# A change to a kernel

A Trainium2 kernel in raw Bass. Each change is traced through the code before it is run; then its result is given, and at the end why.

## The inputs

From the reference program:

~~~python
kernel_name = 'mk_macaron_d2_jaxref_r8_6435d7'
~~~

The reference program's inputs, by name, type and shape:

~~~text
L0_attn_x: float32 [8, 256, 128]
L0_attn_Wq: float32 [4, 128, 128]
L0_attn_bq: float32 [4, 128]
L0_attn_Wk: float32 [4, 128, 128]
L0_attn_bk: float32 [4, 128]
L0_attn_Wv: float32 [4, 128, 128]
L0_attn_bv: float32 [4, 128]
L0_attn_Wo: float32 [4, 128, 128]
L0_attn_bo: float32 [4, 128]
L0_attn_ln1_s: float32 [4, 128]
L0_attn_ln1_b: float32 [4, 128]
L0_attn_W1: float32 [4, 128, 512]
L0_attn_b1: float32 [4, 512]
L0_attn_W2: float32 [4, 512, 128]
L0_attn_b2: float32 [4, 128]
L0_attn_ln2_s: float32 [4, 128]
L0_attn_ln2_b: float32 [4, 128]
L0_ffn_router_w: float32 [8, 128]
L0_ffn_experts_bias: float32 [8]
L0_ffn_w1: float32 [8, 128, 256]
L0_ffn_w3: float32 [8, 128, 256]
L0_ffn_w2: float32 [8, 256, 128]
L0_ffn_sw1: float32 [1, 128, 256]
L0_ffn_sw3: float32 [1, 128, 256]
L0_ffn_sw2: float32 [1, 256, 128]
L1_attn_W_attn: float32 [128, 384]
L1_attn_b_attn: float32 [384]
L1_attn_W_proj: float32 [128, 128]
L1_attn_b_proj: float32 [128]
L1_ffn_gate_w: float32 [8, 128]
L1_ffn_w1: float32 [8, 128, 512]
L1_ffn_w2: float32 [8, 512, 128]
~~~

## The kernel

This version passes the check below. Parts that the changes do not touch are left out, as marked.

~~~python
from contextlib import ExitStack
import concourse.bass as bass
from concourse import mybir
F32 = mybir.dt.float32
F32R = mybir.dt.float32r
BF16 = mybir.dt.bfloat16
U32 = mybir.dt.uint32
I32 = mybir.dt.int32
ALU = mybir.AluOpType
ACT = mybir.ActivationFunctionType
AX = mybir.AxisListType
P = 128
SEQS, SEQ = 8, 256
TOK = SEQS * SEQ
TB = 512
NTB = TOK // TB
TILES = TOK // P
TPB = TB // P
SPB = TB // SEQ
EXP = 8
# ... lines 21 to 28 left out
HEADS, HD = 16, 8
# ... lines 30 to 33 left out
HALF1 = SEQS // 2
UNITS1 = EXP * FT // 2
LAG1, RING1 = 2, 4
ALL0 = NTB * UNITS0
# ... lines 38 to 41 left out
COL = {n: k for k, n in enumerate(PAR_NAMES)}
# ... lines 43 to 51 left out
LN_FFN0, LN_FFN0B, LN_FFN1, LN_ATTN1, LN_FFN1B = range(5)
HALVED = (LN_FFN0, LN_FFN0B, LN_ATTN1)
# ... lines 54 to 63 left out
def a0_count(names, entry):
    def count(name, b):
        return entry + b * len(names) + names.index(name) + 1
# ... lines 67 to 75 left out
class Steps:
    def __init__(self, eng, sem):
        self.eng, self.sem, self.base, self.n = eng, sem, 0, 0
    def did(self, ins):
        self.n += 1
        ins.then_inc(self.sem, 1)
        return self.base + self.n
    def wait(self, mark=None):
        self.eng.wait_ge(self.sem, self.base + self.n if mark is None else mark)
# ... lines 85 to 96 left out
def macaron(nc, a, const, out):
    es = ExitStack()
    with es:
# ... lines 100 to 132 left out
        ln_v = sb("ln_v", [P, NTB, TPB])
        ln_r = sb("ln_r", [P, NTB, TPB])
        ln_t = sb("ln_t", [P, NTB, TPB])
# ... lines 136 to 151 left out
        lg = h1("lg", [P, TILES, EXP])
        mx = h1("mx", [P, TILES, 8])
        ix = h1("ix", [P, TILES, 8], U32)
        ixf = h1("ixf", [P, TILES, 2])
        pr = h1("pr", [P, 2, TILES])
        e21 = h1("e21", [P, TILES])
        oh1 = h1("oh1", [P, TILES, EXP])
        oh2 = h1("oh2", [P, TILES, EXP])
        cwc = h1("cwc", [P, EXP, TILES])
# ... lines 161 to 163 left out
        x_tok = fd("x_tok", [P, TILES, P])
# ... lines 165 to 186 left out
        xt_hi = fe("xt_hi", [P, TILES, P], F32R)
        xt_lo = fe("xt_lo", [P, TILES, P], F32R)
        ysc = Region(fe.at)("ysc", [P, 4, TPB, P])
# ... lines 190 to 197 left out
        oht = Region(oht_at)("oht", [P, 4, TPB, SEQ])
        scm = fe("scm", [P, TILES])
        sce = fe("sce", [P, TILES, EXP])
        scs = fe("scs", [P, TILES])
        scr = fe("scr", [P, TILES])
# ... lines 203 to 208 left out
        gcol = fe("gcol", [P, SEQS, EXP // 2])
        icol = fe("icol", [P, SEQS, EXP // 2])
# ... lines 211 to 217 left out
        bstm = aa("bstm", [P, 2, HG])
        stk = [aa("stk0", [P, 2, HG, TB], F32R), Region(oht_at)("stk1", [P, 2, HG, TB], F32R)]
        hm = aa("hm", [P, 2, TB], F32R)
        vT = aa("vT", [P, TB])
        vaug = [aa("vaug0", [P, TPB, HEADS, 32]), Region(hid_at)("vaug1", [P, TPB, HEADS, 32])]
        ex = aa("ex", [P, SPB, 3, 4, TB])
        smax = aa("smax", [P, 2, 2, 4, HG])
        mneg_r = aa("mneg_r", [P, 2, 2, 4, HG], F32R)
        mneg = aa("mneg", [P, 2, 2, 2, HEADS])
        mT = aa("mT", [2 * HEADS, TB], F32R)
        ot = aa("ot", [P, HG, SEQ])
        orec = aa("orec", [P, 2, HEADS])
        yo = aa("yo", [P, 2, TPB, P])
        yoT_hi = aa("yoT_hi", [P, TB], F32R)
        yoT_lo = aa("yoT_lo", [P, TB], F32R)
        cmask = aa("cmask", [P, TB], BF16)
        ft_ = Region(max(fe.at, aa.at))
        wa_raw = ft_("wa_raw", [P, 4 * P])
        rope = ft_("rope", [P, HG * P + 3])
        ps = es.enter_context(nc.psum_tensor("ps", [P, 8, TB], F32))
        OUT0 = (4, 5, 6, 7)
        LG_BANK, CW_BANK = OUT0[0], OUT0[3]
        cw_dram = nc.dram_tensor("cw_spread", [EXP, TOK], F32, kind="Internal").ap()
        def unit0(n):
            if n < SHARED0:
                return n // HT0, 0, n % HT0
            tb, k = divmod(n - SHARED0, EXP * HT0)
            return tb, 1 + k // HT0, k % HT0
        def last0(tb):
            return SHARED0 + (tb + 1) * EXP * HT0 - 1
        LAST0 = [last0(tb) for tb in range(NTB)]
# ... lines 249 to 255 stand in the diff
            half, k = divmod(g, UNITS1)
            return half, k // 2, k % 2
        XT_BANKS = (0, 1, 6, 7)
        OUT_BANK = (3, 3, 3, 7)
        TURN_BANK = (2, 2, 2, 6)
        A0_WO, A0_XC2, A0_VAR, A0_K, A0_Q, A0_V, A0_XC1 = range(7)
        A0_UP = (A0_XC1, 7, A0_K, A0_Q)
        def blk(t, tb):
            return t[:, tb * TB:(tb + 1) * TB] if isinstance(tb, int) else t[:, bass.ds(tb * TB, TB)]
        def at_(i):
            return slice(i, i + 1) if isinstance(i, int) else bass.ds(i, 1)
        x_loaded = [sem(f"x_loaded{t}") for t in range(NTB)]
        par_loaded = sem("par_loaded")
        w0_loaded = [sem(f"w0_loaded{e}") for e in range(3)]
        wb_loaded = sem("wb_loaded")
        a0_in = sem("a0_in")
        a0_matmul = [sem(f"a0_matmul{t}") for t in range(NTB)]
        a0_square = [sem(f"a0_square{t}") for t in range(NTB)]
        a0_scalar = [sem(f"a0_scalar{t}") for t in range(NTB)]
        a0_vector = [sem(f"a0_vector{t}") for t in range(NTB)]
        ident_ready, const_ready = sem("ident_ready"), sem("const_ready")
        pool_step, act_step, dve_step = sem("pool_step"), sem("act_step"), sem("dve_step")
        xT_ready = sem("xT_ready")
        par_ready, centre_ready = sem("par_ready"), sem("centre_ready")
        ln_in = sem("ln_in")
        xc_ready, sq_ready = sem("xc_ready"), sem("sq_ready")
        var_ready, rs_ready = sem("var_ready"), sem("rs_ready")
        y_done = sem("y_done")
        log_done = sem("log_done")
        lxc_ready, lsq_ready, lxc_copied = sem("lxc_ready"), sem("lsq_ready"), sem("lxc_copied")
        lvar_ready, root_ready, spread_ready = sem("lvar_ready"), sem("root_ready"), sem("spread_ready")
# ... lines 287 to 302 left out
        sc_ready, sub_done, sce_done, prb_ready = sem("sc_ready"), sem("sub_done"), sem("sce_done"), sem("prb_ready")
        pT_ready, top_ready, gi_ps = sem("pT_ready"), sem("top_ready"), sem("gi_ps")
# ... lines 305 to 323 left out
        def _(sp):
            xf = a["L0_attn_x"].rearrange("s t d -> (s t) d")
            for t in range(NTB):
                sp.dma_start(x_tok[:, t * TPB:(t + 1) * TPB, :],
# ... lines 328 to 332 left out
            for k, name in enumerate(PAR_NAMES):
# ... lines 334 to 387 left out
            sp.wait_ge(z_ready, NTB * LN_FFN0B + NTB)
# ... lines 389 to 399 left out
            for s in range(SEQS):
                w = slice(s % SPB * SEQ, (s % SPB + 1) * SEQ)
# ... lines 402 to 409 left out
            for t in range(NTB):
                sp.wait_ge(out_copied, t + 1)
                sp.dma_start(of[t * TB:(t + 1) * TB, :].rearrange("(q p) d -> p q d", p=P),
                             z[:, t * TB:(t + 1) * TB].rearrange("p (q d) -> p q d", q=TPB)).then_inc(out_stored, 16)
# ... lines 414 to 416 left out
        def _(pe):
            def norm_parts(u0, src, busy=()):
                o = NTB * TABLED.index(u0 // NTB)
                def xc(tb):
                    pe.wait_ge(ln_in, u0 + tb + 1)
                    for t, what, value in busy:
                        if t == tb:
                            pe.wait_ge(what, value)
                    pe.matmul(ps[:, BANK_XC + tb, :], centre[:], src(tb), start=True, stop=True).then_inc(xc_ready, 1)
                def var(tb):
                    pe.wait_ge(sq_ready, o + tb + 1)
                    if tb >= 2:
                        pe.wait_ge(log_done, o + tb - 1)
                    pe.matmul(ps[:, BANK_VAR + tb % 2, :], mean_w[:], ln_sq[:, tb, :],
                              start=True, stop=True).then_inc(var_ready, 1)
                def rest(made=0):
                    if made == 0:
                        xc(0)
                        made = 1
                    for tb in range(made, NTB):
                        xc(tb)
                        var(tb - made)
                    for tb in range(NTB - made, NTB):
                        var(tb)
                return xc, rest
            def layer_norm(u0, src, busy=()):
                norm_parts(u0, src, busy)[1]()
            def ln_centre(n, tb):
                pe.wait_ge(ln_in, NTB * n + tb + 1)
                pe.matmul(ps[:, LN_BANK[n][tb], :], centre[:], blk(xr, tb), start=True, stop=True).then_inc(lxc_ready, 1)
# ... lines 447 to 453 stand in the diff
                pe.wait_ge(root_ready, later(n, tb))
                pe.wait_ge(lxc_copied, later(n, tb))
                for q in range(TPB):
                    ins = pe.matmul(ps[:, LN_BANK[n][tb], q * P:(q + 1) * P], ln_r[:, tb, q:q + 1].broadcast_to([P, P]), ident[:],
                                    start=True, stop=True)
                ins.then_inc(spread_ready, 1)
            def scores(n, tb):
                pe.wait_ge(lxc_copied, later(n, tb))
                for t in range(tb * TPB, (tb + 1) * TPB):
                    ins = pe.matmul(ps[:, SC1, t * EXP:(t + 1) * EXP], z[:, t * P:(t + 1) * P],
                                    par[:, COL_GW:COL_GW + EXP], start=True, stop=True)
                if tb == NTB - 1:
                    ins.then_inc(sc_ready, 1)
            def ffn0(call, ln):
                u0, U = NTB * ln, call * ALL0
                def logits(tb):
                    pe.wait_ge(z_ready, u0 + tb + 1)
                    for t in range(tb * TPB, (tb + 1) * TPB):
                        ins = pe.matmul(ps[:, LG_BANK, t * EXP:(t + 1) * EXP], z[:, t * P:(t + 1) * P],
                                        par[:, COL_RW:COL_RW + EXP], start=True, stop=True)
                    if tb == NTB - 1:
                        ins.then_inc(lg_ready, 1)
                def weights():
                    pe.wait_ge(cw_ready, call + 1)
                    pe.transpose(ps[:, CW_BANK, 0:P], cwc[:].rearrange("p e t -> p (e t)"), ident[:]).then_inc(cwT_ps, 1)
                def up(n):
                    tb, e, j = unit0(n)
                    if n >= 2:
                        pe.wait_ge(prod_done, U + n - 1)
                    if call == 0 and j == 0 and (e > 0 or n == 0) and tb == 0:
                        if e <= 4:
                            pe.wait_ge(w0_split, e + 1)
                        else:
                            pe.wait_ge(w0_low, e - 4)
                    for b, c in ((0, 0), (2, H0)):
                        w = slice(c + j * P, c + (j + 1) * P)
                        ins = mm3(pe, ps[:, b + n % 2, :], w0_hi[:, e, w], w0_lo[:, e, w], blk(z_hi, tb), blk(z_lo, tb))
                    ins.then_inc(gu_ready, 1)
                def down(n):
                    tb, e, j = unit0(n)
                    pe.wait_ge(flo_done, U + n + 1)
                    if n == SHARED0 - HT0:
                        pe.wait_ge(cwT_ready, call + 1)
                    w = slice(2 * H0 + j * P, 2 * H0 + (j + 1) * P)
                    mm3(pe, ps[:, OUT0[tb], :], w0_hi[:, e, w], w0_lo[:, e, w], fh[:, n % RING0, :], fl[:, n % RING0, :],
                        start=(e == 0 and j == 0), stop=(e == EXP and j == HT0 - 1)).then_inc(w2_done, 1)
                if call == 1:
                    for tb in range(NTB - 1):
                        ln_spread(ln, tb)
                    ln_variance(ln, NTB - 1)
                    pe.wait_ge(z_ready, u0 + 1)
                    up(0)
                    ln_spread(ln, NTB - 1)
                    logits(0)
                else:
                    logits(0)
                    up(0)
                for tb in range(1, NTB):
                    logits(tb)
                for n in range(1, ALL0):
# ... lines 514 to 536 stand in the diff
                pe.wait_ge(wb_loaded, 16 * (5 + NBLK))
                pe.wait_ge(a0_in, NTB)
                def centred(t, bank, n, b):
                    if b < 0:
                        pe.wait_ge(a0_in, t + 1)
                        src = blk(xr, t)
                    else:
                        pe.wait_ge(a0_vector[t], V0(f"res{n}", b))
                        src = blk(res, t)
                    pe.matmul(ps[:, bank, :], centre[:], src, start=True, stop=True).then_inc(a0_matmul[t], 1)
                def variance(t, bank, n, b):
                    pe.wait_ge(a0_scalar[t], S0(f"sq{n}", b))
                    pe.matmul(ps[:, bank, :], mean_w[:], ln_sq[:, t, :], start=True, stop=True).then_inc(a0_matmul[t], 1)
                def qkv(t, b, n):
                    w = wb[:, b, (1, 0, 2)[n] * P:(1, 0, 2)[n] * P + P]
                    pe.matmul(ps[:, (A0_K, A0_Q, A0_V)[n], :], w, blk(z, t), start=True, stop=True).then_inc(a0_matmul[t], 1)
                def project(t, b):
                    pe.wait_ge(a0_vector[t], V0("V1", b))
                    pe.matmul(ps[:, A0_WO, :], wb[:, b, 3 * P:4 * P], dn[:, t % 2, :], start=True, stop=True).then_inc(a0_matmul[t], 1)
                def up(t, bank, b, k):
                    pe.wait_ge(a0_vector[t], V0("z1", b))
                    pe.matmul(ps[:, bank, :], wb[:, b, (4 + k) * P:(5 + k) * P], blk(z, t),
                              start=True, stop=True).then_inc(a0_matmul[t], 1)
                def down(t, b, k):
                    pe.wait_ge(a0_scalar[t], S0(f"g{k}", b))
                    w = slice(4 * P + F1 + k * P, 4 * P + F1 + (k + 1) * P)
                    pe.matmul(ps[:, A0_WO, :], wb[:, b, w], hid[:, k, :],
                              start=(k == 0), stop=(k == FT - 1)).then_inc(a0_matmul[t], 1)
                for period in range(PERIODS):
                    (ta, ba), rb, rc, rd = a0_roles(period)
# ... lines 567 to 609 left out
                for tb in range(NTB - 1):
                    ln_centre(LN_FFN0B, tb)
                for tb in range(NTB - 1):
                    ln_variance(LN_FFN0B, tb)
                for t in range(NTB):
                    pe.wait_ge(a0_vector[t], V0("z2", NBLK - 1))
                ln_centre(LN_FFN0B, NTB - 1)
# ... lines 617 to 621 left out
            def attn1_weights():
                pe.wait_ge(wqkT_done, 1)
                for n, bank in enumerate((X1[1], Y1[0])):
# ... lines 625 to 629 left out
            def ffn1(call, ln):
                u0 = NTB * ln
                n0, G0, E0 = call * SEQS, call * 2 * UNITS1, call * 2 * EXP
                for tb in range(NTB):
                    pe.wait_ge(lxc_copied, later(ln, tb))
                    for q in range(TPB):
                        ins = pe.transpose(ps[:, XT1[tb], q * P:(q + 1) * P], z[:, tb * TB + q * P:tb * TB + (q + 1) * P], ident[:])
                    ins.then_inc(xt_ps, 1)
                pe.wait_ge(prb_ready, call + 1)
                for half in range(2):
                    ins = pe.transpose(ps[0:SEQS * EXP, PT1, half * P:(half + 1) * P],
# ... lines 641 to 643 left out
                for n, t in enumerate((gates, gidx_f)):
                    ins = pe.transpose(ps[:, GI1, n * 64:(n + 1) * 64], t[:].rearrange("r d k -> r (d k)"), ident[0:64, 0:64])
                ins.then_inc(gi_ps, 1)
# ... lines 647 to 665 left out
                def up(g):
                    half, e, p = unit1(g)
                    if e == 0 and p == 0:
                        pe.wait_ge(xg_done, n0 + (half + 1) * HALF1)
# ... lines 670 to 673 left out
                    x = slice(e * TB + half * SEQ, e * TB + (half + 1) * SEQ)
                    for f in range(2):
                        w = slice((2 * p + f) * P, (2 * p + f + 1) * P)
# ... lines 677 to 691 left out
                def outputs(n):
                    pe.wait_ge(ye_done, E0 + (n // HALF1 + 1) * EXP)
# ... lines 694 to 697 left out
                    for q in range(TPB):
                        ins = pe.transpose(ps[:, X1[n % 2], q * P:(q + 1) * P], yt[:, n, q * P:(q + 1) * P], ident[:])
                    ins.then_inc(yT_ps, 1)
                def scatter(n):
# ... lines 702 to 706 left out
                    for q in range(TPB):
                        ins = pe.matmul(ps[:, Y1[tb % 2], s * SEQ:(s + 1) * SEQ], ysc[:, n % 4, q, :], oht[:, n % 4, q, :],
                                        start=(q == 0), stop=(q == TPB - 1))
# ... lines 710 to 718 left out
                for g in range(2 * UNITS1):
# ... lines 720 to 723 left out
                    if half == 0:
                        if k in (1, 2):
                            indices(HALF1 + k - 1)
                        if k in (4, 7, 10, 13):
                            gather(HALF1 + (k - 4) // 3)
                        if k in (4, 7):
                            indices(HALF1 + 2 + (k - 4) // 3)
# ... lines 731 to 741 left out
                scatter(HALF1 - 1)
                for n in range(HALF1, SEQS):
                    outputs(n)
                    if n > HALF1:
                        scatter(n - 1)
                scatter(SEQS - 1)
            def attn1():
                u0 = NTB * LN_ATTN1
                z0 = NTB * HALVED.index(LN_ATTN1)
# ... lines 751 to 754 left out
                def project_in(tb, quad):
                    bank = 4 * quad
                    for k in range(4 * quad, 4 * quad + 4):
                        hg, n = divmod(k, 2)
                        w = slice(hg * P, (hg + 1) * P)
                        mm3(pe, ps[:, bank + k % 4, :], wst_hi[:, n, w], wst_lo[:, n, w], blk(z_hi, tb), blk(z_lo, tb)).then_inc(qk_ready, 1)
                def products(out, s, a_, b_, lo_a, lo_b, width, hgs, stop):
                    for k, hg in enumerate(hgs):
# ... lines 763 to 790 left out
                def outputs(s, hgs):
                    for hg in hgs:
                        for g in range(4):
                            h = 4 * hg + g
                            lo = hg % 2 * SEQ
                            rows = slice(32 * g, 32 * g + 32)
# ... lines 797 to 812 left out
                def values_turned(tb):
                    pe.wait_ge(vT_done, tb + 1)
                    for q in range(TPB):
                        ins = pe.transpose(ps[:, 1, q * P:(q + 1) * P], vT[:, q * P:(q + 1) * P], ident[:])
                    ins.then_inc(vt_ready, 1)
                def turn(tb):
                    pe.wait_ge(yo_done, SPB * (tb + 1))
                    for q in range(TPB):
# ... lines 821 to 830 left out
                for s in range(-1, SEQS + 1):
# ... lines 832 to 851 left out
                    if s >= 1:
                        if s == SEQS:
                            ln_variance(LN_FFN1B, 0)
                            ln_variance(LN_FFN1B, 1)
# ... lines 856 to 903 left out
                    if s == SEQS - 1:
                        ln_centre(LN_FFN1B, 0)
                        ln_centre(LN_FFN1B, 1)
                turn(NTB - 1)
                ln_centre(LN_FFN1B, 2)
                project_out(NTB - 1)
                scores(LN_FFN1B, 0)
                ln_variance(LN_FFN1B, 2)
                ln_centre(LN_FFN1B, NTB - 1)
                scores(LN_FFN1B, 1)
                scores(LN_FFN1B, 2)
                ln_variance(LN_FFN1B, NTB - 1)
                scores(LN_FFN1B, NTB - 1)
            pe.wait_ge(ident_ready, 1)
            for t in range(NTB):
                pe.wait_ge(x_loaded[t], 16)
                for q in range(TPB):
                    ins = pe.transpose(ps[:, XT_BANKS[t], q * P:(q + 1) * P], x_tok[:, t * TPB + q, :], ident[:])
# ... lines 922 to 931 left out
            ffn0(1, LN_FFN0B)
            ffn1(0, LN_FFN1)
            attn1()
            ffn1(1, LN_FFN1B)
            for t in range(NTB):
                pe.wait_ge(ln_in, NTB * (LN_FFN1B + 1) + t + 1)
                for q in range(TPB):
# ... lines 939 to 941 left out
        def _(act):
            own = Steps(act, act_step)
            def norm_parts(u0, which, halves=True):
                o = NTB * TABLED.index(u0 // NTB)
# ... lines 946 to 953 left out
                def high(tb):
                    act.wait_ge(y_done, NTB * HALVED.index(u0 // NTB) + tb + 1)
# ... lines 956 to 979 left out
            def ln_square(n, tb):
                act.wait_ge(lxc_ready, later(n, tb))
                act.activation(ln_sq[:, tb, :], ps[:, LN_BANK[n][tb], :], ACT.Square).then_inc(lsq_ready, 1)
            def ln_copy(n, tb):
                act.wait_ge(lxc_ready, later(n, tb))
                act.copy(blk(z, tb), ps[:, LN_BANK[n][tb], :]).then_inc(lxc_copied, 1)
            def ln_high(n, tb):
                act.wait_ge(y_done, NTB * HALVED.index(n) + tb + 1)
                act.copy(blk(z_hi, tb), blk(z, tb)).then_inc(zh_done, 1)
            def ffn0(call, ln):
                U, W = call * ALL0, call * (ALL0 - SHARED0)
                act.preload_act_table_set("silu_and_others")
                if call == 1:
                    ln_square(ln, NTB - 1)
                    ln_copy(ln, NTB - 1)
                    for tb in range(NTB - 1):
                        ln_high(ln, tb)
                def gate(n):
                    act.wait_ge(gu_ready, U + n + 1)
                    if n >= 2:
                        act.wait_ge(prod_done, U + n - 1)
                    act.activation(fs[:, n % 2, :], ps[:, n % 2, :], ACT.Silu).then_inc(silu_done, 1)
                def high(n):
                    if n < SHARED0:
                        act.wait_ge(prod_done, U + n + 1)
                    else:
                        act.wait_ge(weighed, W + n - SHARED0 + 1)
                    if n >= RING0:
                        act.wait_ge(w2_done, U + n - RING0 + 1)
                    act.copy(fh[:, n % RING0, :], fp[:, n % RING0, :]).then_inc(fhi_done, 1)
                def weigh_two():
                    act.wait_ge(e21_in, call + 1)
                    act.activation(e21[:], e21[:], ACT.Tanh, scale=0.5).then_inc(e21_ready, 1)
                def weights():
                    act.wait_ge(cwT_ps, call + 1)
                    act.copy(cwT[:], ps[:, CW_BANK, 0:P]).then_inc(cwT_ready, 1)
                def split_high(e):
                    act.wait_ge(w0_loaded[2], 16 * W0_LOADS[2])
                    act.copy(w0_hi[:, e, :], w0_raw[:, e, :]).then_inc(w0_hi_ready, 1)
                for n in range(ALL0):
                    gate(n)
                    if call == 1 and n == 0:
                        ln_high(ln, NTB - 1)
                    if n == 1:
# ... lines 1024 to 1040 stand in the diff
            def attn0():
                def column(name, b):
                    return par[:, COL[name] * NBLK + b:COL[name] * NBLK + b + 1]
                def square(t, bank, n, b):
                    act.wait_ge(a0_matmul[t], M0(f"xc{n}", b))
                    act.activation(ln_sq[:, t, :], ps[:, bank, :], ACT.Square).then_inc(a0_scalar[t], 1)
                def root(t, n, b):
                    act.wait_ge(a0_matmul[t], M0(f"var{n}", b))
                    which = 0 if b < 0 else 1
                    act.activation(ln_rs[:, t, :], ps[:, A0_VAR, :], ACT.Ln, bias=eps[:, which:which + 1]).then_inc(a0_scalar[t], 1)
                    act.wait_ge(a0_scalar[t], S0(f"ln{n}", b))
                    act.activation(ln_rs[:, t, :], ln_rs[:, t, :], ACT.Exp, scale=-0.5).then_inc(a0_scalar[t], 1)
                def features(t, b):
                    act.wait_ge(a0_matmul[t], M0("k", b))
                    act.activation(ek[:, t % 2, :], ps[:, A0_K, :], ACT.Exp, bias=column("bk", b)).then_inc(a0_scalar[t], 1)
                    act.wait_ge(a0_matmul[t], M0("q", b))
                    act.activation(eq[:, t % 2, :], ps[:, A0_Q, :], ACT.Exp, bias=column("bq", b)).then_inc(a0_scalar[t], 1)
                def inverse(t, b):
                    act.wait_ge(a0_vector[t], V0("dn1", b))
                    act.activation(zr[:, t % 2, :], dn[:, t % 2, :], ACT.Ln).then_inc(a0_scalar[t], 1)
                    act.wait_ge(a0_scalar[t], S0("ln_z", b))
                    act.activation(zr[:, t % 2, :], zr[:, t % 2, :], ACT.Exp, scale=-1.0).then_inc(a0_scalar[t], 1)
                def gelu1(t, b):
                    act.wait_ge(a0_matmul[t], M0("wo", b))
                    act.activation(a1[:, t % 2, :], ps[:, A0_WO, :], ACT.Gelu_apprx_tanh, scale=-1.0,
                                   bias=column("bo", b)).then_inc(a0_scalar[t], 1)
                def gelu2(t, b):
                    act.wait_ge(a0_scalar[t], S0("gelu1", b))
                    act.activation(a2[:, t % 2, :], a1[:, t % 2, :], ACT.Gelu_apprx_tanh).then_inc(a0_scalar[t], 1)
                def hidden(t, b, k):
# ... lines 1071 to 1110 left out
                for tb in range(NTB - 1):
                    ln_square(LN_FFN0B, tb)
                for tb in range(NTB - 1):
                    ln_copy(LN_FFN0B, tb)
            def ffn1(call, ln):
# ... lines 1116 to 1118 left out
                def turned(tb):
                    t = NTB * call + tb
                    act.wait_ge(xt_ps, t + 1)
                    act.wait_ge(root_ready, later(ln, tb))
                    if tb >= 2:
                        act.wait_ge(xt_done, t - 1)
                    for q in range(TPB):
                        ins = act.activation(xtf[:, tb % 2, q * P:(q + 1) * P], ps[:, XT1[tb], q * P:(q + 1) * P], ACT.Copy,
# ... lines 1127 to 1129 left out
                    act.copy(xt_hi[:, tb * TPB:(tb + 1) * TPB, :], xtf[:, tb % 2, :].rearrange("p (q d) -> p q d", d=P)).then_inc(xth_done, 1)
# ... lines 1131 to 1145 left out
                def attn1_high():
                    act.wait_ge(wa_loaded, 16 * 3)
                    act.wait_ge(wa_ps, 2)
                    for n, bank in enumerate((X1[1], Y1[0])):
                        own.did(act.copy(wst_hi[:, n, :], ps[:, bank, :]))
                    own.did(act.copy(wvp_hi[:].rearrange("p n c -> p (n c)"), wa_raw[:, 2 * P:]))
                    own.wait()
                    act.sem_inc(wst_done, 1)
                def gated(n):
# ... lines 1155 to 1157 left out
                    for q in range(TPB):
                        ins = act.activation(ysc[:, n % 4, q, :], ps[:, X1[n % 2], q * P:(q + 1) * P], ACT.Copy, scale=gcol[:, n, q:q + 1])
# ... lines 1160 to 1165 left out
                for n in range(HALF1):
                    gathered(n)
                for g in range(2 * UNITS1):
                    half, k = divmod(g, UNITS1)
                    gelu(g)
                    if half == 0:
                        if k < EXP // 2:
                            split_high(EXP // 2 + k)
                        if k in (4, 7, 10, 13):
                            gathered(HALF1 + (k - 4) // 3)
# ... lines 1176 to 1180 left out
                for n in range(HALF1, SEQS):
                    gated(n)
            def attn1():
# ... lines 1184 to 1211 left out
                for s in range(-1, SEQS + 1):
# ... lines 1213 to 1230 left out
                    if s == SEQS - 1:
                        ln_square(LN_FFN1B, 0)
                        ln_square(LN_FFN1B, 1)
                        ln_copy(LN_FFN1B, 0)
                        ln_copy(LN_FFN1B, 1)
                turn(NTB - 1)
                ln_square(LN_FFN1B, 2)
                ln_copy(LN_FFN1B, 2)
                ln_square(LN_FFN1B, NTB - 1)
                ln_copy(LN_FFN1B, NTB - 1)
# ... lines 1241 to 1248 left out
            ffn0(1, LN_FFN0B)
            ffn1(0, LN_FFN1)
            attn1()
            ffn1(1, LN_FFN1B)
            for t in range(NTB):
                act.wait_ge(outT_ready, t + 1)
                act.copy(z[:, t * TB:(t + 1) * TB], ps[:, t, :]).then_inc(out_copied, 1)
        @block.vector
        def _(dve):
            own = Steps(dve, dve_step)
            def halves(hi, lo, src):
                own.did(dve.tensor_copy(hi, src))
                own.wait()
                return dve.tensor_tensor(lo, src, f32(hi), ALU.subtract)
            def layer_norm(u0):
                o = NTB * TABLED.index(u0 // NTB)
                def normal(tb):
                    dve.wait_ge(rs_ready, o + tb + 1)
                    dve.tensor_tensor(blk(z, tb), ps[:, BANK_XC + tb, :], ln_rs[:, tb, :], ALU.mult).then_inc(y_done, 1)
                    dve.wait_ge(y_done, zh0 + tb + 1)
                def low(tb):
                    dve.wait_ge(zh_done, zh0 + tb + 1)
                    dve.tensor_tensor(blk(z_lo, tb), blk(z, tb), f32(blk(z_hi, tb)), ALU.subtract).then_inc(z_ready, 1)
                zh0 = NTB * HALVED.index(u0 // NTB)
                for tb in range(NTB):
                    normal(tb)
                    if tb >= 1:
                        low(tb - 1)
                low(NTB - 1)
# ... lines 1278 to 1284 stand in the diff
                own.wait()
                for step in range(ROOT_STEPS):
                    own.did(dve.tensor_tensor(t, r, r, ALU.mult))
                    own.wait()
                    own.did(dve.scalar_tensor_tensor(out=t, in0=t, scalar=-0.5, in1=v, op0=ALU.mult, op1=ALU.mult))
                    own.wait()
                    ins = dve.scalar_tensor_tensor(out=r, in0=t, scalar=1.5, in1=r, op0=ALU.add, op1=ALU.mult)
                    if step < ROOT_STEPS - 1:
                        own.did(ins)
                        own.wait()
                ins.then_inc(root_ready, last + 1 - first)
            def ln_scale(n, tb):
                dve.wait_ge(spread_ready, later(n, tb))
                dve.tensor_tensor(blk(z, tb), ps[:, LN_BANK[n][tb], :], blk(z, tb), ALU.mult).then_inc(y_done, 1)
            def ln_low(n, tb):
                dve.wait_ge(zh_done, NTB * HALVED.index(n) + tb + 1)
                dve.tensor_tensor(blk(z_lo, tb), blk(z, tb), f32(blk(z_hi, tb)), ALU.subtract).then_inc(z_ready, 1)
            def ffn0(call, ln):
                U, W = call * ALL0, call * (ALL0 - SHARED0)
                out_done = a0_in if call == 0 else ln_in
                full = [P, TILES, EXP]
                def best():
                    dve.wait_ge(lg_ready, call + 1)
                    own.did(dve.tensor_tensor(lg[:], ps[:, LG_BANK, 0:TILES * EXP].rearrange("p (t e) -> p t e", e=EXP),
                                              bias_e[:, None, :].broadcast_to(full), ALU.add))
                    own.wait()
                    for t in range(TILES):
                        own.did(dve.max(mx[:, t, :], lg[:, t, :]))
                    own.wait()
                    dve.tensor_tensor(e21[:], mx[:, :, 0], mx[:, :, 1], ALU.subtract).then_inc(e21_in, 1)
# ... lines 1315 to 1317 left out
                def choose():
                    own.wait()
# ... lines 1320 to 1323 left out
                    own.wait()
# ... lines 1325 to 1327 left out
                    own.wait()
                    for n, oh in ((0, oh1), (1, oh2)):
                        own.did(dve.tensor_tensor(oh[:], oh[:], pr[:, n, :, None].broadcast_to(full), ALU.mult))
                    own.wait()
# ... lines 1332 to 1344 left out
                def add(tb):
                    dve.wait_ge(w2_done, U + last0(tb) + 1)
                    dve.scalar_tensor_tensor(out=blk(xr, tb), in0=ps[:, OUT0[tb], :], scalar=0.5, in1=blk(xr, tb),
# ... lines 1348 to 1366 left out
                places(0, TILES // 2)
                product(2)
                places(TILES // 2, TILES)
                product(3)
                choose()
                for n in range(4, ALL0):
# ... lines 1373 to 1375 left out
                    if call == 0 and n in W0_EARLY:
                        split(1 + W0_EARLY.index(n))
                    if n - LAG0 - 2 in LAST0:
                        add(LAST0.index(n - LAG0 - 2))
                add(NTB - 1)
                if call == 1:
                    ln_root(LN_FFN1, 0, NTB - 1)
            def attn0():
# ... lines 1384 to 1410 left out
                def features(t, b):
# ... lines 1412 to 1418 left out
                    for s in range(SPB):
                        w, n = slice(s * SEQ, (s + 1) * SEQ), t * SPB + s
# ... lines 1421 to 1430 left out
                    for s in range(SPB):
                        w, n = slice(s * SEQ, (s + 1) * SEQ), t * SPB + s
                        dve.tensor_scalar(dn[:, i, w], qq[:, i, w], ksum[:, n:n + 1], EPS_Z, ALU.mult,
                                          ALU.add).then_inc(a0_vector[t], 1)
                def sums(t, b):
                    dve.wait_ge(a0_matmul[t], M0("v", b))
                    for s in range(SPB):
                        w, n = slice(s * SEQ, (s + 1) * SEQ), t * SPB + s
# ... lines 1439 to 1441 left out
                def value(t, b):
# ... lines 1443 to 1449 left out
                    for s in range(SPB):
                        w, n = slice(s * SEQ, (s + 1) * SEQ), t * SPB + s
# ... lines 1452 to 1479 left out
            def ffn1(call, ln):
                n0, G0, E0 = call * SEQS, call * 2 * UNITS1, call * 2 * EXP
                full = [P, TILES, EXP]
                dve.wait_ge(sc_ready, call + 1)
                dve.wait_ge(root_ready, later(ln, NTB - 1))
                own.did(dve.tensor_tensor(sce[:], ps[:, SC1, 0:TILES * EXP].rearrange("p (t e) -> p t e", e=EXP),
                                          ln_r[:].rearrange("p b q -> p (b q)")[:, :, None].broadcast_to(full), ALU.mult))
                own.wait()
                own.did(dve.tensor_reduce(scm[:], sce[:], AX.X, ALU.max))
                own.wait()
                dve.tensor_tensor(sce[:], sce[:], scm[:, :, None].broadcast_to(full), ALU.subtract).then_inc(sub_done, 1)
                dve.wait_ge(sce_done, call + 1)
                own.did(dve.tensor_reduce(scs[:], sce[:], AX.X, ALU.add))
                own.wait()
                own.did(dve.reciprocal(scr[:], scs[:]))
                own.wait()
                for half in range(2):
                    ins = dve.tensor_tensor(prb[:, half, :, :], sce[:].rearrange("p (n h) e -> p h n e", h=2)[:, half],
                                            scr[:].rearrange("p (n h) -> p h n", h=2)[:, half, :, None].broadcast_to([P, SEQS, EXP]),
                                            ALU.mult)
                    if half == 0:
                        own.did(ins)
                own.wait()
                ins.then_inc(prb_ready, 1)
                dve.wait_ge(pT_ready, call + 1)
                own.did(dve.tensor_copy(tk[:, 0, :], ps[0:SEQS * EXP, PT1, 0:SEQ]))
                for r in range(CAP // 8):
                    w = slice(8 * r, 8 * r + 8)
                    own.wait()
                    own.did(dve.max(gates[:, 0, w], tk[:, r % 2, :]))
                    own.wait()
                    own.did(dve.max_index(gidx[:, w], gates[:, 0, w], tk[:, r % 2, :]))
                    if r < CAP // 8 - 1:
                        own.did(dve.match_replace(tk[:, (r + 1) % 2, :], gates[:, 0, w], tk[:, r % 2, :], -1.0))
                own.wait()
                own.did(dve.tensor_copy(gates[:, 1, :], gates[:, 0, :]))
                own.did(dve.tensor_copy(gidx_f[:], gidx[:, None, :].broadcast_to([SEQS * EXP, 2, CAP])))
                own.wait()
# ... lines 1518 to 1529 stand in the diff
                        dve.wait_ge(xg_ps, n0 + n - 1)
                    for half in range(2):
                        ins = dve.tensor_scalar(onehot[:, n % 2, half, :], ps[:, X1[n % 2], :], iota_p[:, half:half + 1], None, ALU.is_equal)
                        if half == 0:
                            own.did(ins)
                    ins.then_inc(oh_done, 1)
                def output(n):
                    half, e = divmod(n, EXP)
                    dve.wait_ge(hw2_done, G0 + 2 * n + 2)
                    dve.tensor_scalar(yt[:, half * HALF1:(half + 1) * HALF1, e * CAP:(e + 1) * CAP],
                                      ps[:, OUT1[n % 2], 0:SEQ].rearrange("p (n k) -> p n k", k=CAP), 0.5, None,
                                      ALU.mult).then_inc(ye_done, 1)
                def attn1_turned():
                    dve.wait_ge(wa_ps, 1)
                    dve.tensor_copy(wqkT[:].rearrange("p n c -> p (n c)"), ps[:, X1[0], 0:2 * P]).then_inc(wqkT_done, 1)
                def attn1_halves():
                    dve.wait_ge(wst_done, 1)
                    for n, bank in enumerate((X1[1], Y1[0])):
                        own.did(dve.tensor_tensor(wst_lo[:, n, :], ps[:, bank, :], f32(wst_hi[:, n, :]), ALU.subtract))
                    own.did(dve.tensor_tensor(wvp_lo[:].rearrange("p n c -> p (n c)"), wa_raw[:, 2 * P:],
                                              f32(wvp_hi[:]).rearrange("p n c -> p (n c)"), ALU.subtract))
                    own.did(dve.tensor_copy(bst[:].rearrange("p n h -> p (n h)"), ps[:, Y1[1], 0:2 * HG]))
                    own.wait()
                    for n in range(2):
                        own.did(dve.tensor_scalar(bstm[:, n, :], bst[:, n, :], rope[:, HG * P + n:HG * P + n + 1], None, ALU.mult))
                    own.did(dve.tensor_scalar(bst[:, 1, :], bst[:, 1, :], rope[:, HG * P + 2:HG * P + 3], None, ALU.add))
                    own.wait()
                    dve.sem_inc(wa_done, 1)
                def places(n):
                    if n >= 4:
                        dve.wait_ge(scat_ready, n0 + n - 3)
                    for q in range(TPB):
                        ins = dve.tensor_scalar(oht[:, n % 4, q, :], iota_t[:], icol[:, n, q:q + 1], None, ALU.is_equal)
                        if q < TPB - 1:
                            own.did(ins)
                    ins.then_inc(oht_done, 1)
# ... lines 1566 to 1573 stand in the diff
                select(6)
                output(1)
                output(2)
                select(7)
                for n in range(3, EXP):
                    output(n)
                if call == 0:
                    attn1_turned()
                places(0)
                if call == 0:
                    attn1_halves()
                output(EXP)
                places(1)
                output(EXP + 1)
                places(2)
                places(3)
                output(EXP + 2)
                output(EXP + 3)
                places(4)
                output(EXP + 4)
                places(5)
                add(0)
                output(EXP + 5)
                output(EXP + 6)
                places(6)
                output(EXP + 7)
                places(7)
                for tb in range(1, NTB):
                    add(tb)
            def attn1():
                layer_norm(NTB * LN_ATTN1)
                def normalise(s):
# ... lines 1606 to 1608 left out
                    own.wait()
# ... lines 1610 to 1625 left out
                def maximum(s, k, n):
                    dve.wait_ge(s_ready, 3 * s + n + 1)
                    bank = 4 if k == 1 else 0
                    hgs = slice(0, HG) if k == 0 else slice(2 * k - 2, 2 * k)
# ... lines 1630 to 1632 left out
                def maxima(s):
# ... lines 1634 to 1637 left out
                    own.wait()
                    own.did(dve.tensor_copy(mneg[:, s % 2, :, 0, :], hi))
                    own.wait()
# ... lines 1641 to 1668 left out
                ln_root(LN_FFN1B, 0, NTB - 1)
# ... lines 1670 to 1676 left out
            own.wait()
# ... lines 1678 to 1680 left out
            own.wait()
# ... lines 1682 to 1684 left out
            ffn0(1, LN_FFN0B)
            ffn1(0, LN_FFN1)
            attn1()
            ffn1(1, LN_FFN1B)
        @block.gpsimd
        def _(pool):
            own = Steps(pool, pool_step)
            own.did(pool.memset(ident[:], 0.0))
            own.wait()
# ... lines 1694 to 1697 left out
            for n, v in enumerate((EPS_OUT, EPS_IN, EPS_Z)):
                own.did(pool.memset(eps[:, n:n + 1], v))
            own.wait()
# ... lines 1701 to 1703 left out
            own.wait()
# ... lines 1705 to 1708 left out
            own.wait()
# ... lines 1710 to 1714 left out
            own.wait()
            pool.sem_inc(const_ready, 1)
            def ffn0(call):
                U = call * ALL0
                for n in range(ALL0):
# ... lines 1720 to 1723 left out
                    if call == 0 and n in W0_LATE:
                        e = 5 + W0_LATE.index(n)
                        pool.wait_ge(w0_hi_ready, W0_LATE.index(n) + 1)
                        pool.tensor_tensor(w0_lo[:, e, :], w0_raw[:, e, :], f32(w0_hi[:, e, :]), ALU.subtract).then_inc(w0_low, 1)
            def ffn1(call):
                def turned(tb):
                    pool.wait_ge(xtf_done, NTB * call + tb + 1)
                    pool.wait_ge(xth_done, NTB * call + tb + 1)
                    w = slice(tb * TPB, (tb + 1) * TPB)
# ... lines 1733 to 1747 left out
                for n in range(HALF1):
# ... lines 1749 to 1751 left out
                for n in range(HALF1, SEQS):
                    gathered(n)
            def attn1_masks():
                pool.wait_ge(ln_in, NTB * LN_ATTN1 + NTB)
                own.did(pool.memset(cmask[:], 0.0))
                own.wait()
                own.did(pool.affine_select(out=cmask[:], in_=cmask[:], pattern=[[0, TB // P], [-1, P]],
                                           compare_op=ALU.is_ge, fill=NEG, base=0, channel_multiplier=1))
                own.wait()
                pool.sem_inc(cmask_done, 1)
                for v in vaug:
                    own.did(pool.memset(v[:], 0.0))
                    own.wait()
                    own.did(pool.memset(v[:, :, :, HD:HD + 1], 1.0))
                own.wait()
# ... lines 1767 to 1786 left out
def _const():
# ... lines 1788 to 1792 left out
    for h in range(HEADS):
        hg, g = divmod(h, 4)
        for part in range(PARTS):
            for m in range(HD // 2):
                even, odd = h * HD + 2 * m, h * HD + 2 * m + 1
                to = hg * P + 32 * g + HD * part + 2 * m
                c[even, to], c[odd, to] = cos[h, m], -sin[h, m]
                c[odd, to + 1], c[even, to + 1] = cos[h, m], sin[h, m]
# ... lines 1801 to 1811 left out
def kernel(**inputs):
# ... lines 1813 to 1822 left out
    for i, (shape, dtype) in enumerate(_OUTS):
# ... lines 1824 to 1828 left out
~~~

## The check

Each version is built for the chip and then run in the instruction-level simulator with its race detector on. The run must end, and the outputs must be finite and agree with the reference within bounds. A version can fail by a data race, a semaphore race, a deadlock, NaN or inf, wrong values, a read of memory that it has not written, or a refusal by the build. The simulator fills memory that was never written with NaN and refuses most reads of bytes that still belong to an earlier tile.

## Change 1, to the kernel above

~~~diff
--- before.py
+++ after.py
@@ -249,7 +249,8 @@
         H1, OUT1, X1, Y1 = (0, 1), (2, 3), (4, 5), (6, 7)
         XT1, SC1, PT1, GI1 = (5, 6, 7, 0), 4, 1, 2
         LN_BANK = {LN_FFN0B: (4, 5, 6, 7), LN_FFN1: OUT0, LN_FFN1B: (0, 1, 3, 5)}
-        LN_VAR = {LN_FFN0B: 3, LN_FFN1: 2, LN_FFN1B: 2}
+        LN_VAR = {LN_FFN0B: 3, LN_FFN1: SC1, LN_FFN1B: 2}
+        VAR_AT = TILES * EXP
         def later(n, tb):
             return NTB * sorted(LN_BANK).index(n) + tb + 1
         def unit1(g):
@@ -447,7 +448,7 @@
             def ln_variance(n, tb):
                 pe.wait_ge(lsq_ready, later(n, tb))
                 for q in range(TPB):
-                    c = tb * TPB + q
+                    c = VAR_AT + tb * TPB + q
                     ins = pe.matmul(ps[:, LN_VAR[n], c:c + 1], ln_sq[:, tb, q * P:(q + 1) * P], mean_w[:, 0:1], start=True, stop=True)
                 ins.then_inc(lvar_ready, 1)
             def ln_spread(n, tb):
@@ -514,23 +515,18 @@
                     up(n)
                     if n >= LAG0:
                         down(n - LAG0)
+                    if call == 1:
+                        if n - 8 in LAST0[:NTB - 1]:
+                            ln_centre(LN_FFN1, LAST0.index(n - 8))
+                        if n - 11 in LAST0[:NTB - 1]:
+                            scores(LN_FFN1, LAST0.index(n - 11))
+                            ln_variance(LN_FFN1, LAST0.index(n - 11))
                     if n == LAG0 + 1:
                         weights()
                 for n in range(ALL0 - LAG0, ALL0):
                     down(n)
-                    if call == 1 and n == ALL0 - 4:
-                        ln_centre(LN_FFN1, 0)
-                        ln_centre(LN_FFN1, 1)
-                    if call == 1 and n == ALL0 - 3:
-                        ln_centre(LN_FFN1, 2)
-                    if call == 1 and n == ALL0 - 2:
-                        ln_variance(LN_FFN1, 0)
-                        ln_variance(LN_FFN1, 1)
                 if call == 1:
-                    ln_variance(LN_FFN1, 2)
                     ln_centre(LN_FFN1, NTB - 1)
-                    for tb in range(NTB - 1):
-                        scores(LN_FFN1, tb)
                     ln_variance(LN_FFN1, NTB - 1)
                     scores(LN_FFN1, NTB - 1)
             def attn0():
@@ -1024,17 +1020,15 @@
                         weigh_two()
                     if n >= 1:
                         high(n - 1)
+                    if call == 1 and n - 9 in LAST0[:NTB - 1]:
+                        ln_square(LN_FFN1, LAST0.index(n - 9))
+                        ln_copy(LN_FFN1, LAST0.index(n - 9))
                     if n == LAG0 + 1:
                         weights()
                     if call == 0 and n in W0_LATE:
                         split_high(5 + W0_LATE.index(n))
                 high(ALL0 - 1)
                 if call == 1:
-                    ln_square(LN_FFN1, 0)
-                    ln_square(LN_FFN1, 1)
-                    ln_square(LN_FFN1, 2)
-                    for tb in range(NTB - 1):
-                        ln_copy(LN_FFN1, tb)
                     ln_square(LN_FFN1, NTB - 1)
                     ln_copy(LN_FFN1, NTB - 1)
                     act.preload_act_table_set(LN_EXP)
@@ -1278,7 +1272,7 @@
             def ln_root(n, first, last):
                 v, r, t = (x[:, first:last + 1, :] for x in (ln_v, ln_r, ln_t))
                 dve.wait_ge(lvar_ready, later(n, last))
-                own.did(dve.tensor_scalar(v, ps[:, LN_VAR[n], first * TPB:(last + 1) * TPB].rearrange("p (b q) -> p b q", q=TPB),
+                own.did(dve.tensor_scalar(v, ps[:, LN_VAR[n], VAR_AT + first * TPB:VAR_AT + (last + 1) * TPB].rearrange("p (b q) -> p b q", q=TPB),
                                           EPS_OUT, None, ALU.add))
                 own.wait()
                 own.did(dve.tensor_scalar(r.bitcast(I32), v.bitcast(I32), -0.5, ROOT_SEED, ALU.mult, ALU.add))
@@ -1518,12 +1512,13 @@
                 sh = [SEQS * EXP, EXP, CAP]
                 dve.tensor_tensor(blockd[:], gidx_f[:, 0:1, :].broadcast_to(sh), m8[:, :, None].broadcast_to(sh),
                                   ALU.mult).then_inc(top_ready, 1)
-                dve.wait_ge(gi_ps, call + 1)
-                for odd in range(2):
-                    r = slice(64 * odd, 64 * odd + 64)
-                    for k, t in enumerate((gcol, icol)):
-                        own.did(dve.tensor_copy(t[r, :, :], ps[r, GI1, k * 64:(k + 1) * 64].rearrange("p (n q o) -> p n q o", q=EXP // 2, o=2)[:, :, :, odd]))
-                own.wait()
+                def columns():
+                    dve.wait_ge(gi_ps, call + 1)
+                    for odd in range(2):
+                        r = slice(64 * odd, 64 * odd + 64)
+                        for k, t in enumerate((gcol, icol)):
+                            own.did(dve.tensor_copy(t[r, :, :], ps[r, GI1, k * 64:(k + 1) * 64].rearrange("p (n q o) -> p n q o", q=EXP // 2, o=2)[:, :, :, odd]))
+                    own.wait()
                 def select(n):
                     dve.wait_ge(ib_ready, n0 + n + 1)
                     if n >= 2:
@@ -1566,8 +1561,11 @@
                 def add(tb):
                     dve.wait_ge(scat_ready, n0 + SPB * (tb + 1))
                     dve.tensor_tensor(blk(xr, tb), ps[:, Y1[tb % 2], :], blk(xr, tb), ALU.add).then_inc(ln_in, 1)
-                for n in range(HALF1):
-                    select(n)
+                select(0)
+                select(1)
+                columns()
+                select(2)
+                select(3)
                 select(4)
                 select(5)
                 output(0)
~~~

### Trace

1. The diff, in order.
- `LN_VAR[LN_FFN1]` goes from bank 2 to `SC1` = 4; `VAR_AT = TILES * EXP`.
- `ln_variance` writes columns `VAR_AT + tb * TPB + q`, for all three norms.
- PE `ffn0` call 1: centre, scores and variance of LN_FFN1 blocks 0..2 move from the tail into the unit loop (offsets 8 and 11). Block 3 stays in the tail.
- ACT `ffn0` call 1: square and copy of blocks 0..2 move into the loop at offset 9.
- DVE `ln_root` reads at `VAR_AT`.
- DVE `ffn1`: the `gcol`/`icol` copies become `columns()`, called after `select(1)`.

2. Shapes. TOK = 2048, TILES = 16, NTB = 4, TPB = 4, VAR_AT = 128. Variances take columns 128..143 and scores take 0..127, all inside one 512-column bank, so bounds and bytes are disjoint. Writer and reader use the same offset: block 0 writes 128..131, block 3 writes 140..143, and `ln_root(…, 0, 3)` reads 128:144. LN_FFN0B stays in bank 3 and LN_FFN1B in bank 2.

3. Can the centre in the loop hang? `ln_centre(LN_FFN1, 0)` waits for `ln_in` 4*2+0+1 = 9, given by DVE `add(0)` at its n = last+LAG0+2. PE waits at n = last+8, after `up(last+8)` and `down(last+8-LAG0)`. The add is reachable if LAG0 <= 6. The definition of LAG0 is left out. The removed test `n == ALL0 - 4`, inside `range(ALL0 - LAG0, ALL0)`, had to be met in the passing code, so LAG0 >= 4. With 4, the add is at last+6, already fed by PE. The upper side is not printed, and no hang can be shown.

4. Does ACT reach its part? At n = last+9 it does `gate(n)`, which needs `up(last+9)`, issued by PE after the centre at last+8. After `high(n-1)`, it squares and copies. PE at last+11 waits for `lxc_copied` and `lsq_ready` from there. `up(last+11)` needs `prod_done` of unit last+9, whose gate precedes the square. The order is acyclic. Block 2 needs last0(2)+11 < ALL0; last0(2) = ALL0-1-8*HT0, which holds for HT0 >= 2. HT0 is left out.

5. Semaphore counts. LN_FFN1 is second in sorted `LN_BANK`, so `later` gives 5..8. Centre, square, copy and variance each run blocks 0, 1, 2, then 3, one increment each, so no wait can be met by a different block.

6. Is bank 4 free for centre 0? It held the tb 0 accumulator; `add(0)` reads it and then increments `ln_in`. Accumulators of blocks 1..3 are in banks 5, 6 and 7. A `start=True` into bank 4 clears bits of bank 4 only, so the open groups are untouched.

7. Scores 0 then overwrite bank 4, which ACT's square and copy have read. `scores` waits only for `lxc_copied`. ACT issues the square before the copy, and the Trainium skill's page on PSUM calls the ScalarE queue strict FIFO. Is FIFO enough for completion? That page does not spell it out for reads. The printed code relies on the same thing elsewhere: `select` puts only the second half's increment on `oh_done`. The read of `ln_sq` is held by `lsq_ready`. No fault can be established here.

8. Early `ln_copy` writes `blk(z, tb)`. Readers of z in call 1 are `logits`, `ln_high` and `ln_low`. `logits` is issued on PE before the centre, whose `lxc_ready` ACT awaits. `ln_low` increments `z_ready`, awaited by `logits`. `up` reads `z_hi` and `z_lo`, not z. Closed. `ln_sq[:, tb, :]` was last read by the LN_FFN0B variance, earlier on PE. Whether `ln_sq` shares bytes with the unit buffers is in left-out lines.

9. `columns()` later: it reads GI1 = bank 0. The next printed writer of bank 0 is `up(0)` into H1, behind `pe.wait_ge(xg_done, n0 + (half + 1) * HALF1)` = n0+4. That needs gather 3, hence `select(3)`, which DVE issues after `columns()` and its `own.wait()`. `icol` is first read by `places(0)` and `gcol` by ACT after outputs; both come later. The wait on `gi_ps` moved with the block. The banks of `gather` are left out, but it also runs among the units that occupy H1 and OUT1.

10. Now the tail of `ffn0` call 1 on PE: `ln_centre(LN_FFN1, 3)`, `ln_variance(LN_FFN1, 3)`, `scores(LN_FFN1, 3)`. The variance's last matmul raises `lvar_ready` to 8. DVE, after `add(NTB - 1)`, runs `dve.wait_ge(lvar_ready, later(n, last))` with 8, and reads `ps[:, LN_VAR[n], …]`: bank 4, all 128 partitions, columns 128..143. PE meanwhile goes to scores 3, whose only wait is `lxc_copied` >= 8, from ACT. It writes `ps[:, SC1, t * EXP:…]` for t = 12..15: bank 4, columns 96..127.

11. Does anything order that DVE read against those PE writes? `scores` has no wait on a DVE semaphore; `root_ready` is awaited on PE only in `ln_spread`, not used here. DVE waits for `sc_ready` only later, in `ffn1`. Nothing does. The columns are disjoint, but the Trainium skill's page on PSUM says that a TensorE write and a VectorE read in the same bank and quadrant collide even at disjoint columns, and that guards go by bank, not address. Before the change the variance was in bank 2, so the pair did not share a bank.

12. Can timing hide it? ACT copies 512 columns after its square, while PE does four variance matmuls after the same square. Scores 3 may start straight after the variance, just when DVE is released. Overlap is plausible, and an order-based check needs no overlap.

13. The other variances: LN_FFN1B reads bank 2 with scores in bank 4, and LN_FFN0B uses bank 3 with no scores. Only LN_FFN1 has the shared bank.

14. Weighing: counts, bytes and loop order hold as far as printed. Unseen LAG0 and HT0 leave a small chance of a hang. The unordered pair in bank 4 is present on every schedule, though it escapes a check that compares bytes alone. The forecast is a data race by PSUM bank: DVE `ln_root` reading variances against PE `scores(LN_FFN1, 3)`.

Verdict before the run: it fails with a data race (chance of passing: 36 in 100).

### Result

The version failed with a data race.

~~~text
PsumBankConflict: PSUM bank conflict (core 0): DVE READ(ps) and the earlier PE WRITE(ps) both use PSUM bank 4, partitions 0-31, and nothing orders them: the earlier instruction is PE instruction #1692 and engine DVE is only synchronized with PE instructions through #1688.
Prior Instruction I-2843 :  PE Matmult out=[dt.float32@ps_set+2168:[[4096, 128], [1, 8]]] in=[dt.float32@par_53_set+64:[[72, 128], [1, 8]], dt.float32@z_50_set+1920:[[2048, 128], [1, 128]]] start_tensor_calc=True stop_tensor_calc=True tile_size=(128, 128) tile_position=(0, 0)  update:S[sc_ready]++1
Current Instruction I-9291 : DVE TensorScalarPtr wait:S[lvar_ready]>=8 out=[dt.float32@ln_v_63_set:[[16, 128], [1, 16]]] in=[dt.float32@ps_set+2176:[[4096, 128], [1, 16]], 0.00001] op0=AluOpType.add reverse0=False op1=AluOpType.bypass reverse1=False apply_transpose=False is_tensor_scalar_addr=False is_scalar_tensor_tensor=False is_tensor_tensor_scan=False negate_second_output=False  update:S[dve_step]++1
~~~

## Trying a fix

Step 11 found it: the DVE read behind `lvar_ready` >= 8 takes bank 4 at +2176, and PE #1692, the last score matmul at +2168, follows #1688, the last one DVE knows. A repair must put the scores before the increment to 8.

~~~diff
--- before.py
+++ after.py
@@ -528,6 +528,6 @@
                 if call == 1:
                     ln_centre(LN_FFN1, NTB - 1)
+                    scores(LN_FFN1, NTB - 1)
                     ln_variance(LN_FFN1, NTB - 1)
-                    scores(LN_FFN1, NTB - 1)
             def attn0():
                 pe.wait_ge(wb_loaded, 16 * (5 + NBLK))
~~~

All scores of LN_FFN1 now precede the matmul that raises `lvar_ready` to 8, so `ln_root` is ordered after every PE write in bank 4. Counts stay, and ACT's square and copy of block 3 wait for neither call, so no cycle arises. Later writers of bank 4 likely stand behind `prb_ready`. The remaining risk is the later `columns()`, whose GI1 is bank 2, and the left-out gather banks; both look ordered, so passing is likely. Chance of passing: 86 in 100.

The patched version passed the check.

The pass confirms that the scores of block 3 were the only access that the checker held against `ln_root`; the patched version was not run on a chip. The patch cures the fault, since the increment to 8 now follows every score of `LN_FFN1`. The change keeps its shared bank and loop order. The last variance gives up its possible overlap with ACT's copy of block 3. The forecast's "must" is too strict: a wait on PE for `root_ready` at 8, in front of the scores of block 3, would order the pair as well. A separate bank is no simple remedy, because inside the unit loop `up` uses banks 0 to 3 and the accumulators in `OUT0` take banks 4 to 7. The forecast guesses at later writers of bank 4 and at `gather`, whose lines are partly left out.

## Why change 1 failed

A PSUM bank is guarded by bank and quadrant, even at disjoint columns: so say the message and the Trainium skill's PSUM page. Before the change the variances had bank 2 to themselves at that point, so scores issued behind the last increment were harmless. That page measured a status-1004 error and wrong read data for overlapping TensorE writes and VectorE reads; on a chip the results would be at risk whenever the two overlap.

The trace in hindsight. The decision came in steps 10 and 11, which hold. Step 9 is false where it says "it reads GI1 = bank 0": the tuple gives `GI1` = 2, and 0 is `XT1[3]`. Bank 2 is `OUT1[0]`, so its argument about `up(0)` guards the wrong bank; that `columns()` is safe is likely, since the patched version leaves it unchanged and passed. Steps 3 and 4 rested on the left-out `LAG0` and `HT0`, step 8 partly on unseen buffer addresses. Step 8's list of the readers of z is also incomplete: `ln_scale` reads `blk(z, tb)` too, which does no harm because `ln_high` waits for its `y_done`. The patched version keeps the loop offsets 8, 9 and 11, which settles the hang doubts. It also keeps `scores` behind `lxc_copied` only, so step 7's doubt is settled for the checker.

To carry over. When a change moves a PSUM result to another bank, list every other user of that bank until the last read, and require that semaphores order any two engines that touch the same quadrant of it, even where the columns are disjoint. A matmul issued after the one that raised the reader's semaphore is not covered by that semaphore.
